# A change to a kernel

A Trainium2 kernel in raw Bass. Each change is traced through the code before it is run; then its result is given, and at the end why.

## The inputs

The reference program's inputs, by name, type and shape:

~~~text
x: float32 [2, 1024, 2048]
ctx_4096: float32 [2, 2048, 2048]
L0_xattn_x1_scale: float32 [1]
L0_xattn_x1_zp: float32 [1]
L0_xattn_x2_scale: float32 [1]
L0_xattn_x2_zp: float32 [1]
L0_ffn_weight: float32 [2048, 2048]
L0_ffn_bias: float32 [2048]
L0_ffn_centroids: float32 [64, 2048]
L0_ffn_assignments: int32 [2048]
~~~

## The kernel

This version passes the check below. Parts that the changes do not touch are left out, as marked.

~~~python
from contextlib import ExitStack
import concourse.bass as bass
from concourse import mybir
ALU = mybir.AluOpType
ACT = mybir.ActivationFunctionType
AX = mybir.AxisListType
F32 = mybir.dt.float32
F16 = mybir.dt.float16
BF16 = mybir.dt.bfloat16
U8 = mybir.dt.uint8
I32 = mybir.dt.int32
P = 128
EPS = 1e-5
# ... lines 14 to 19 left out
def bass_xattn_ffn(nc, x, xT, ctx_t, params, w_t, cent_t, bias_t, assign_b, out_t):
    M, D = x.shape
    B, NT, HALVES, _, KH, _ = ctx_t.shape
    NK = HALVES * KH
    MB = M // B
    C = cent_t.shape[2]
    G = 512
    MT = MB // P
    OT = w_t.shape[0]
    GB, GA = MB // G, M // G
    T_ALL = B * NT
    assert B == 2 and NK * P == D and NT * P == D and OT == NT and MT == 8 and GB == 2
    y_dram = nc.dram_tensor("y_spill", (NT, P, M), F32, kind="Internal").ap()
    with ExitStack() as ctx:
        def sb(name, shape, dt):
            return ctx.enter_context(nc.sbuf_tensor(name, shape, dt))
        def sem(name):
            return ctx.enter_context(nc.semaphore(name))
        XY = sb("XY", [P, NT, M], F32)
        XYh = XY[:, :, :].rearrange("p n m -> p (n m)").bitcast(F16).rearrange("p (n m) -> p n m", n=NT)
        R0 = sb("R0", [P, 2 * NK * MB], U8)
# ... lines 41 to 46 stand in the diff
        acc0 = sb("acc0", [P, MB], F32)
        ident = sb("ident", [P, P], F16)
        onesN = sb("onesN", [P, P], F32)
        ones16 = sb("ones16", [P, P], F16)
        par = sb("par", [P, 4], F32)
        cst = sb("cst", [P, 16], F32)
        flag = sb("flag", [P, 1], I32)
        dparts = sb("dparts", [P, 2, 3], BF16)
# ... lines 55 to 61 stand in the diff
        rsel = sb("rsel", [P, 2, OT], F32)
# ... lines 63 to 69 stand in the diff
        def xs(t):
            return XY[:, bass.ds(2 * (t % XR), 2), MB:2 * MB]
        def xs_part(t, c):
            return XY[:, 2 * (t % XR) + c // 2, MB + (c % 2) * G:MB + (c % 2) * G + G]
        def q1T(b, k):
            if b == 1:
                return q1T1[:, k, :]
            n, h = NT // 2 + k // 2, k % 2
            return XYh[:, n, 2 * MB + h * MB:2 * MB + (h + 1) * MB]
        lnv = RX[:, :].bitcast(F32).rearrange("p (s m) -> p s m", s=4)
        MR, TT, acc1 = lnv[:, 0, :], [lnv[:, 1, :], lnv[:, 2, :]], lnv[:, 3, :]
        accs = [acc0[:, :], acc1]
        w_f = [RC[:, :, :].rearrange("p s n -> p (s n)").bitcast(F32), R0[:, 0:4 * D].bitcast(F32)]
        w_hi = [R0[:, 4 * D + 4 * D * s:4 * D + 4 * D * s + 2 * D].bitcast(F16).rearrange("p (k o) -> p k o", k=NK)
                for s in range(2)]
        w_lo = [R0[:, 6 * D + 4 * D * s:6 * D + 4 * D * s + 2 * D].bitcast(F16).rearrange("p (k o) -> p k o", k=NK)
                for s in range(2)]
        r0_rest = 12 * D
# ... lines 88 to 93 left out
        asg_i = xq[0:C, 0:2 * G].bitcast(I32)
        asg_f, asg_n = acc0[0:C, 0:G], acc0[0:C, G:2 * G]
        t_out = [acc0[:, 0:G], acc0[:, G:2 * G]]
        diag = xq[:, :].rearrange("p (t m) -> p t m", m=P)
        sst = sb("sst", [P, 3, MT], F32)
        qsel = sb("qsel", [P, B * MT], F32)
        hmax = sb("hmax", [P, B, C], F16)
        hall = sb("hall", [P, C], F16)
        csel = sb("csel", [C, 1], F16)
        cidx = sb("cidx", [C, 1], F32)
        cidx_i = sb("cidx_i", [C, 1], I32)
        ps = [ctx.enter_context(nc.psum_tensor(f"ps{i}", [P, G], F32)) for i in range(8)]
        ps_t = [ps[4 + h][:, :].bitcast(F16).rearrange("p (k m) -> p k m", m=P) for h in range(2)]
        (x_in0, x_in1, c_in0, c_in1, par_in, xt_in0, xt_in1, misc_in, asg_in, cent_in, w_in0, w_in1, y_in0, y_in1,
         spilled0, spilled1, stored0, stored1) = [sem(n) for n in (
            "x_in0 x_in1 c_in0 c_in1 par_in xt_in0 xt_in1 misc_in asg_in cent_in w_in0 w_in1 y_in0 y_in1 "
            "spilled0 spilled1 stored0 stored1").split()]
# ... lines 111 to 120 stand in the diff
            "hi_ready lo_ready").split()]
        wmax_ready, wall_ready, wscale_step, wscale_ready, whi_ready, wlo_ready = [
            sem(n) for n in "wmax_ready wall_ready wscale_step wscale_ready whi_ready wlo_ready".split()]
        cmax_ready, call_ready, cscale_step, chi_ready, clo_ready = [
            sem(n) for n in "cmax_ready call_ready cscale_step chi_ready clo_ready".split()]
        (logit_ready, soft_step, shift_ready, exp_ready, hits_ready, count_ready, csel_ready, rows_ready, rsel_ready,
         diag_ready, qb_ready, qbc_ready, onehot_step) = [sem(n) for n in (
            "logit_ready soft_step shift_ready exp_ready hits_ready count_ready csel_ready rows_ready rsel_ready "
            "diag_ready qb_ready qbc_ready onehot_step").split()]
        waited = sem("waited")
        dense_ready, masked_ready, final_step, osc_ready = [
            sem(n) for n in "dense_ready masked_ready final_step osc_ready".split()]
        banks = [[0, 1, 4, 5], [2, 3, 6, 7]]
        def place(o, g):
# ... lines 135 to 140 stand in the diff
                eng.wait_ge(s, value)
        def apart(eng, value):
            if not isinstance(value, int):
                eng.sem_inc(waited)
        def col(n):
            return cst[:, n:n + 1]
        block = ctx.enter_context(nc.Block())
        @block.sync
        def _(sp):
            def load_x(t, s):
                wait(sp, u8_ready, t - XR + 1)
                apart(sp, t)
                wait(sp, x_in[s], 8 * (t - s))
                apart(sp, t)
# ... lines 155 to 192 stand in the diff
                load_ctx(NT + n + 1)
                load_xT(1, n + 1, 1 - p)
            with sp.Fori(0, NT // 2 - 1) as i:
# ... lines 196 to 202 stand in the diff
            sp.dma_start(w_f[1], w_t[1]).then_inc(w_in[1], 16)
            def load_w(o, s):
                wait(sp, wlo_ready, o - 1)
                sp.dma_start(w_f[s], w_t[o]).then_inc(w_in[s], 16)
            def load_y(o, s):
                sp.dma_start(yt[:, s, :], y_dram[o]).then_inc(y_in[s], 16)
            def store(o, s):
                wait(sp, final_step, 2 * GA * (o + 1))
                sp.dma_start(out_t[o], yt[:, s, :]).then_inc(stored[s], 16)
            wait(sp, lo_ready, T_ALL)
            for s in range(2):
                wait(sp, spilled[s], 16 * T_ALL // 2)
# ... lines 215 to 218 left out
            for s in range(2):
                store(s, s)
                wait(sp, stored[s], 16)
                load_y(2 + s, s)
            with sp.Fori(1, OT // 2 - 1) as j:
                for s in range(2):
# ... lines 225 to 227 left out
                    wait(sp, stored[s], 16 * (j + 1))
                    load_y(o + 2, s)
            store(OT - 2, 0)
            for g in range(GA):
                wait(sp, final_step, 2 * (GA * (OT - 1) + g + 1))
                sp.dma_start(out_t[OT - 1, :, g * G:(g + 1) * G], yt[:, 1, g * G:(g + 1) * G]).then_inc(stored[1], 16)
            wait(sp, stored[0], 16 * (OT // 2))
            wait(sp, stored[1], 16 * (OT // 2 - 1 + GA))
        @block.gpsimd
        def _(pool):
            pool.memset(ident[:, :], 0.0).then_inc(consts, 1)
            pool.wait_ge(consts, 1)
            pool.affine_select(out=ident[:, :], in_=ident[:, :], compare_op=ALU.not_equal, fill=1.0,
                               base=0, pattern=[[-1, P]], channel_multiplier=1).then_inc(consts, 1)
            pool.memset(onesN[:, :], 1.0 / D).then_inc(consts, 1)
            pool.memset(ones16[:, :], 1.0).then_inc(consts, 1)
            pool.iota(cidx_i[:, :], pattern=[[0, 1]], base=0, channel_multiplier=1).then_inc(consts, 1)
            pool.wait_ge(consts, 5)
            pool.tensor_copy(cidx[:, :], cidx_i[:, :]).then_inc(consts, 1)
            def over_partitions(o, s):
                wait(pool, wmax_ready, o + 1)
# ... lines 249 to 262 stand in the diff
                for s in range(2):
                    spill_y(1, 2 * i + s, s)
            over_partitions(0, 0)
            pool.wait_ge(cmax_ready, 1)
            pool.partition_all_reduce(wst[:, 2, 1:2], wst[:, 2, 0:1], P, bass.bass_isa.ReduceOp.max).then_inc(call_ready, 1)
            over_partitions(1, 1)
            pool.wait_ge(consts, 6)
            pool.wait_ge(attn_ready, T_ALL * GB)
            pool.wait_ge(varp_ready, GB)
            for h in range(D // G):
                part = slice(h * G, (h + 1) * G)
# ... lines 274 to 277 left out
                pool.tensor_scalar(asg_n, asg_f, 0.0, float(C), ALU.is_lt, ALU.mult).then_inc(onehot_step, 1)
                pool.wait_ge(onehot_step, 5 * h + 2)
                pool.tensor_tensor(asg_f, asg_f, asg_n, ALU.add).then_inc(onehot_step, 1)
                pool.wait_ge(onehot_step, 5 * h + 3)
                pool.tensor_scalar(asg_f, asg_f, 0.0, float(C - 1), ALU.max, ALU.min).then_inc(onehot_step, 1)
                pool.wait_ge(onehot_step, 5 * h + 4)
                pool.tensor_scalar(onehot[:, part], asg_f, cidx[:, 0:1], None, ALU.is_equal).then_inc(onehot_step, 1)
                pool.wait_ge(onehot_step, 5 * h + 5)
            with pool.Fori(1, OT // 2) as j:
                for s in range(2):
# ... lines 288 to 301 stand in the diff
                    apart(act, m)
                    if b == 0:
                        dst = XYh[:, NT // 2 + 4 * h:NT // 2 + 4 * h + 4, 2 * MB:4 * MB].rearrange(
                            "p n (h m) -> p n h m", h=2)[:, :, :, bass.ts(m, P)]
                        src = ps_t[h].rearrange("p (n h) m -> p n h m", h=2)
# ... lines 307 to 323 stand in the diff
                apart(act, j)
                act.activation(TT[s], XY[:, j, b * MB:(b + 1) * MB], ACT.Square).then_inc(sq_ready, 1)
            def high(b, j, s):
                wait(act, xn_ready, b * NT + j + 1)
                apart(act, j)
                act.activation(XYh[:, j, 2 * b * MB:(2 * b + 1) * MB], TT[s], ACT.Copy).then_inc(hi_ready, 1)
            def mean_rows(b):
                for g in range(GB):
                    wait(act, mean_ready, GB * b + g + 1)
                    act.activation(MR[:, g * G:(g + 1) * G], ps[4 + g][:, :], ACT.Copy).then_inc(mu_ready, 1)
# ... lines 334 to 364 stand in the diff
            step0(MT - 2, 0)
            step0(MT - 1, 1, last=True)
            place_q1T(1, 2 * MT - 1, MT - 1)
            mean_rows(0)
# ... lines 369 to 375 stand in the diff
            with act.Fori(1, NT // 4) as i:
                square0(i)
            std_rows(0)
# ... lines 379 to 389 stand in the diff
                wait(act, wscale_ready, o + 1)
                if isinstance(o, int) and o < 2:
                    act.wait_ge(attn_ready, T_ALL * GB)
                elif isinstance(o, int) and o < 4:
                    act.wait_ge(dense_ready, place(o - 2, GA - 1))
                else:
                    act.wait_ge(dense_ready, GA * (o - 1))
                act.activation(w_hi[s].rearrange("p k o -> p (k o)"), w_f[s], ACT.Identity,
                               scale=wst[:, s, 4:5]).then_inc(whi_ready, 1)
# ... lines 399 to 401 left out
            act.activation(c_hi, c_f, ACT.Identity, scale=wst[:, 2, 4:5]).then_inc(chi_ready, 1)
# ... lines 403 to 405 left out
            with act.Fori(3, NT // 2) as i:
# ... lines 407 to 412 left out
            for b in range(B):
                act.wait_ge(shift_ready, b + 1)
                act.activation(soft, soft, ACT.Exp, scale=wst[:, 2, 6:7]).then_inc(exp_ready, 1)
            for r in range(GA):
                act.wait_ge(qb_ready, r + 1)
                act.activation(q_bc[:, r * G:(r + 1) * G], ps[7 - r % 2][:, :], ACT.Copy).then_inc(qbc_ready, 1)
            def mask_rows(o, s):
                wait(act, osc_ready, o + 1)
                for g in range(GA):
# ... lines 422 to 424 left out
                    act.activation(t_out[g % 2], ps[banks[s][g]][:, :], ACT.Identity, scale=osc[:, s, :],
                                   bias=bcol(o)).then_inc(masked_ready, 1)
# ... lines 427 to 439 left out
        def _(dve):
# ... lines 441 to 445 left out
            dve.wait_ge(par_in, 16)
            for a, (s, z, inv, nzi, d) in enumerate(((0, 1, INV_S1, NZI1, D1), (2, 3, INV_S2, NZI2, D2))):
                link(dve.reciprocal(col(inv), par[:, s:s + 1]))
                link(dve.tensor_scalar(col(nzi), par[:, z:z + 1], ZMAX, -ZMAX, ALU.min, ALU.max))
                link(dve.tensor_scalar(col(nzi), col(nzi), ROUND, None, ALU.add))
                link(dve.tensor_scalar(col(nzi), col(nzi), ROUND, -1.0, ALU.subtract, ALU.mult))
                link(dve.scalar_tensor_tensor(out=col(d), in0=col(nzi), scalar=-1.0, in1=par[:, z:z + 1],
                                              op0=ALU.mult, op1=ALU.subtract))
                link(dve.tensor_copy(dres[:, a:a + 1], col(d)))
                for part in range(3):
                    link(dve.tensor_copy(dparts[:, a, part:part + 1], dres[:, a:a + 1]))
                    link(dve.tensor_tensor(dres[:, a:a + 1], dres[:, a:a + 1], dparts[:, a, part:part + 1], ALU.subtract))
            link(dve.tensor_tensor(col(S12), par[:, 0:1], par[:, 2:3], ALU.mult))
            link(dve.tensor_scalar(col(SCRATCH), col(D1), 0.0, None, ALU.not_equal))
            link(dve.tensor_scalar(col(SCRATCH + 1), col(D2), 0.0, None, ALU.not_equal))
            dve.tensor_tensor(flag[:, :], col(SCRATCH), col(SCRATCH + 1), ALU.add).then_inc(const_ready, 1)
            def stats(t, s):
                dve.wait_ge(x_in[s], 8 * (t - s) + 16)
                apart(dve, t)
                for c in range(4):
                    last = dve.bn_stats(bnst[:, s, c, :], xs_part(t, c))
                last.then_inc(stat_step, 1)
# ... lines 468 to 506 stand in the diff
                else:
                    dve.wait_ge(acc_ready, b * NT + n)
                    dve.tensor_tensor(accs[b], accs[b], yv, ALU.add).then_inc(acc_ready, 1)
            def centre(b, j, s):
                dve.wait_ge(spilled[s], 8 * (b * NT + j - s) + 16)
                v = XY[:, j, b * MB:(b + 1) * MB]
                dve.tensor_tensor(v, v, MR, ALU.subtract).then_inc(xc_ready, 1)
            def add_square(b, j, s):
                dve.wait_ge(sq_ready, b * NT + j + 1)
                if isinstance(j, int) and j == 0:
                    dve.tensor_copy(accs[b], TT[s]).then_inc(accv_ready, 1)
                else:
                    dve.wait_ge(accv_ready, b * NT + j)
                    dve.tensor_tensor(accs[b], accs[b], TT[s], ALU.add).then_inc(accv_ready, 1)
            def inverse_std(b):
                base = 4 * b
                for g in range(GB):
                    dve.wait_ge(varp_ready, GB * b + g + 1)
                    last = dve.tensor_scalar(MR[:, g * G:(g + 1) * G], ps[4 + g][:, :], EPS, None, ALU.add)
                last.then_inc(vt_ready, 1)
                dve.wait_ge(vroot_ready, b + 1)
                dve.reciprocal(TT[0], TT[0]).then_inc(r_step, 1)
                dve.wait_ge(r_step, base + 1)
                dve.tensor_tensor(TT[1], TT[0], TT[0], ALU.mult).then_inc(r_step, 1)
                dve.wait_ge(r_step, base + 2)
                dve.scalar_tensor_tensor(out=MR, in0=TT[1], scalar=-0.5, in1=MR, op0=ALU.mult, op1=ALU.mult).then_inc(r_step, 1)
                dve.wait_ge(r_step, base + 3)
                dve.scalar_tensor_tensor(out=MR, in0=MR, scalar=1.5, in1=TT[0], op0=ALU.add, op1=ALU.mult).then_inc(r_step, 1)
                dve.wait_ge(r_step, base + 4)
            def scale_rows(b, j, s):
                wait(dve, hi_ready, b * NT + j - 1)
                wait(dve, lo_ready, b * NT + j - 1)
                dve.scalar_tensor_tensor(out=TT[s], in0=XY[:, j, b * MB:(b + 1) * MB], scalar=XN_SCALE, in1=MR,
                                         op0=ALU.mult, op1=ALU.mult).then_inc(xn_ready, 1)
            def low(b, j, s):
# ... lines 542 to 577 stand in the diff
                    n = 2 * i + p
                    for s in range(2):
                        part(2 * j + p, s)
                    add_attention(1, n, p)
                    add_sum(1, n)
            def centre_part(jj, s):
                j = 2 * jj + s
                centre(0, j, s)
                if isinstance(j, int) and j == 0:
                    return
                add_square(0, j - 1, 1 - s)
            def scale_part(jj, s):
                j = 2 * jj + s
                scale_rows(0, j, s)
                if isinstance(j, int) and j == 0:
# ... lines 593 to 603 left out
            def scale_chain(slot, from_sem, count, step, base):
# ... lines 605 to 608 left out
                dve.tensor_scalar(wbits[:, slot, :], big.bitcast(I32), 0x7F800000, None, ALU.bitwise_and).then_inc(step, 1)
                dve.wait_ge(step, base + 2)
                e = wbits[:, slot, :].bitcast(F32)
                dve.reciprocal(inv_e, e).then_inc(step, 1)
# ... lines 613 to 615 left out
            def scale_w(o, s):
                inv_e, sc = scale_chain(s, wall_ready, o + 1, wscale_step, 3 * o)
                dve.tensor_scalar(sc, inv_e, SPLIT_TOP, None, ALU.mult).then_inc(wscale_ready, 1)
# ... lines 619 to 643 left out
            dve.tensor_scalar(sc, inv_e, SPLIT_TOP, None, ALU.mult).then_inc(cscale_step, 1)
            dve.wait_ge(cscale_step, 4)
            dve.tensor_scalar(wst[:, 2, 6:7], wst[:, 2, 5:6], 1.0 / TEMPERATURE, None, ALU.mult).then_inc(clo_ready, 1)
            low_w(0, 0)
            dve.wait_ge(chi_ready, 1)
            dve.scalar_tensor_tensor(out=c_lo, in0=c_f, scalar=sc, in1=c_hi, op0=ALU.mult, op1=ALU.subtract).then_inc(clo_ready, 1)
            dve.wait_ge(mu_ready, 2 * GB)
# ... lines 651 to 672 left out
            for b in range(B):
# ... lines 674 to 676 left out
                dve.tensor_tensor(sv, lg, wide(mx), ALU.subtract).then_inc(shift_ready, 1)
# ... lines 678 to 685 left out
            dve.wait_ge(onehot_step, 5 * (D // G))
            for t in range(B * MT):
                last = dve.tensor_scalar(diag[:, t, :], ident[:, :], qsel[:, t:t + 1], None, ALU.mult)
            last.then_inc(diag_ready, 1)
            dve.wait_ge(count_ready, 1)
            dve.tensor_scalar(csel[:, :], ps[6][0:C, 0:1], 0.0, None, ALU.is_gt).then_inc(csel_ready, 1)
            dve.wait_ge(misc_in, 16)
            dve.wait_ge(rows_ready, 1)
            dve.tensor_copy(rsel[:, 0, :], ps[6][:, 64:64 + OT]).then_inc(rsel_ready, 1)
            dve.wait_ge(rsel_ready, 1)
            dve.tensor_tensor(rsel[:, 1, :], rsel[:, 0, :], bias_sb[:, :], ALU.mult).then_inc(rsel_ready, 1)
            dve.wait_ge(rsel_ready, 2)
            dve.wait_ge(qbc_ready, GA)
            def out_scale(o, s):
# ... lines 700 to 702 left out
                dve.tensor_tensor(osc[:, s, :], wst[:, s, 5:6], r, ALU.mult).then_inc(osc_ready, 1)
            def finish(o, s):
                dve.wait_ge(y_in[s], 16 * (o // 2 + 1))
                for g in range(GA):
                    n = GA * o + g
                    dve.wait_ge(masked_ready, n + 1)
                    dve.tensor_tensor(t_out[g % 2], t_out[g % 2], q_bc[:, g * G:(g + 1) * G], ALU.mult).then_inc(final_step, 1)
                    dve.wait_ge(final_step, 2 * n + 1)
                    yv = yt[:, s, g * G:(g + 1) * G]
                    dve.tensor_tensor(yv, yv, t_out[g % 2], ALU.add).then_inc(final_step, 1)
# ... lines 713 to 721 left out
                finish_and_next(s, s)
            with dve.Fori(1, OT // 2 - 1) as j:
                for s in range(2):
                    finish_and_next(2 * j + s, s)
            for s in range(2):
# ... lines 727 to 785 stand in the diff
                with pe.If(fraction != 0):
                    part(True)
# ... lines 788 to 796 stand in the diff
                for t in range(MT):
                    acc = ps[6 + b][:, t * C:(t + 1) * C]
                    for k in range(NK):
                        hi = XYh[:, k, 2 * b * MB + t * P:2 * b * MB + (t + 1) * P]
                        lo = XYh[:, k, (2 * b + 1) * MB + t * P:(2 * b + 1) * MB + (t + 1) * P]
                        ch, cl = c_hi[:, k * C:(k + 1) * C], c_lo[:, k * C:(k + 1) * C]
                        pe.matmul(acc, hi, ch, start=(k == 0), stop=False)
                        pe.matmul(acc, hi, cl, start=False, stop=False)
                        last = pe.matmul(acc, lo, ch, start=False, stop=(k == NK - 1))
                last.then_inc(logit_ready, 1)
            def dense(s, g, follow=False):
                b, mg = g // GB, g % GB
                acc = ps[banks[s][g]][:, :]
                for k in range(NK):
                    if follow:
                        pe.wait_ge(lo_ready, NT + k + 1)
                    hi = XYh[:, k, 2 * b * MB + mg * G:2 * b * MB + (mg + 1) * G]
# ... lines 814 to 816 left out
                    last = pe.matmul(acc, w_lo[s][:, k, :], hi, start=False, stop=(k == NK - 1))
                last.then_inc(dense_ready, 1)
# ... lines 819 to 830 left out
            pe.matmul(ps[6][0:C, 0:1], hall[:, :], ones16[:, 0:1], start=True, stop=True).then_inc(count_ready, 1)
            pe.wait_ge(csel_ready, 1)
            pe.wait_ge(onehot_step, 5 * (D // G))
            for o in range(OT):
                last = pe.matmul(ps[6][:, 64 + o:65 + o], onehot[:, o * P:(o + 1) * P], csel[:, :], start=True, stop=True)
            last.then_inc(rows_ready, 1)
            pe.wait_ge(diag_ready, 1)
            pe.wait_ge(rsel_ready, 1)
            for r in range(GA):
                wait(pe, qbc_ready, r - 1)
                for c in range(G // P):
                    last = pe.matmul(ps[7 - r % 2][:, c * P:(c + 1) * P], ones16[:, :], diag[:, r * (G // P) + c, :],
                                     start=True, stop=True)
                last.then_inc(qb_ready, 1)
# ... lines 845 to 854 left out
def kernel(x, ctx_4096, L0_xattn_x1_scale, L0_xattn_x1_zp, L0_xattn_x2_scale, L0_xattn_x2_zp,
# ... lines 856 to 859 left out
    b, rows, d = x.shape
# ... lines 861 to 882 left out
~~~

## The check

Each version is built for the chip and then run in the instruction-level simulator with its race detector on. The run must end, and the outputs must be finite and agree with the reference within bounds. A version can fail by a data race, a semaphore race, a deadlock, NaN or inf, wrong values, a read of memory that it has not written, or a refusal by the build. The simulator fills memory that was never written with NaN and refuses most reads of bytes that still belong to an earlier tile. The race detector takes semaphore waits and drains, with what follows from them, as order. Queue order serves between TensorE's matmuls and transposes, except in the row-tile case below; on another engine it does not order a compute instruction's write after an earlier compute instruction's read, whatever the distance. It also counts as data races, when nothing orders them, two engines on one PSUM bank and 32-partition quadrant, reads included; two matmuls from different row tiles of one tiling mode into one bank and quadrant; and two Pool instructions in which different Q7 cores both read or both write the same 16 partitions, the cores being counted from each operand's start partition. A wait on an engine's compute instruction covers its earlier compute instructions. Most reads of SBUF or PSUM bytes last written under another tensor's name are refused, padding included.

## Change 1, to the kernel above

~~~diff
--- before.py
+++ after.py
@@ -41,6 +41,8 @@
         RX = sb("RX", [P, 2 * D * 4], U8)
         xu8 = sb("xu8", [P, D], U8)
         xq = sb("xq", [P, D], F16)
+        xu = [xu8[:, :], RX[:, 0:D]]
+        xqs = [xq[:, :], RX[:, 2 * D:4 * D].bitcast(F16)]
         RC = sb("RC", [P, 2, KH * P * 4], U8)
         cu8 = sb("cu8", [P, 2, KH * P], U8)
         RQ = sb("RQ", [P, 2 * NK * P * 2], U8)
@@ -55,7 +57,7 @@
         dres = sb("dres", [P, 2], F32)
         bnst = sb("bnst", [P, 2, 4, 6], F32)
         mv = sb("mv", [P, 2, 2], F32)
-        vst = sb("vst", [P, 2, 6], F32)
+        vst = sb("vst", [P, 4, 2], F32)
         bias_sb = sb("bias_sb", [P, OT], F32)
         wst = sb("wst", [P, 3, 8], F32)
         wbits = sb("wbits", [P, 3, 1], I32)
@@ -63,7 +65,9 @@
         osc = sb("osc", [P, 2, 1], F32)
         ctx_f = [RC[:, h, :].bitcast(F32).rearrange("p (k n) -> p k n", k=KH) for h in range(2)]
         cu = [cu8[:, h, :].rearrange("p (k n) -> p k n", k=KH) for h in range(2)]
-        q2 = RQ[:, :].bitcast(F16).rearrange("p (s k n) -> p s k n", s=2, k=NK)
+        q2_a = RQ[:, :].bitcast(F16).rearrange("p (s k n) -> p s k n", s=2, k=NK)
+        q2_b = RX[:, 2 * D * 2:].bitcast(F16).rearrange("p (s k n) -> p s k n", s=2, k=NK)
+        q2 = [q2_a[:, 0], q2_a[:, 1], q2_b[:, 0], q2_b[:, 1]]
         q1T1 = R0[:, :].bitcast(F16).rearrange("p (k m) -> p k m", k=NK)
         yt = RX[:, :].bitcast(F32).rearrange("p (s d) -> p s d", s=2)
         XR = 4
@@ -111,10 +115,11 @@
         x_in, c_in, w_in, y_in, stored = [x_in0, x_in1], [c_in0, c_in1], [w_in0, w_in1], [y_in0, y_in1], [stored0, stored1]
         xt_in, spilled = [xt_in0, xt_in1], [spilled0, spilled1]
         consts, const_step, const_ready = [sem(n) for n in "consts const_step const_ready".split()]
-        stat_step, var_ready, root_ready, rstd_step, norm_ready, u8_ready, xq_ready, tp_ready, q1_ready = [
-            sem(n) for n in "stat_step var_ready root_ready rstd_step norm_ready u8_ready xq_ready tp_ready q1_ready".split()]
-        cu8_ready, q2_ready, attn_ready, y_ready, acc_ready = [
-            sem(n) for n in "cu8_ready q2_ready attn_ready y_ready acc_ready".split()]
+        stat_step, var_ready, root_ready, rstd_step, inv_ready, norm_ready, u8_ready, xq_ready, tp_ready, q1_ready = [
+            sem(n) for n in "stat_step var_ready root_ready rstd_step inv_ready norm_ready u8_ready xq_ready tp_ready q1_ready".split()]
+        cu8_ready0, cu8_ready1, q2_ready, attn_ready, y_ready, acc_ready = [
+            sem(n) for n in "cu8_ready0 cu8_ready1 q2_ready attn_ready y_ready acc_ready".split()]
+        cu8_ready = [cu8_ready0, cu8_ready1]
         (mean_ready, mu_ready, xc_ready, sq_ready, accv_ready, varp_ready, vt_ready, vroot_ready, r_step, xn_ready, hi_ready,
          lo_ready) = [sem(n) for n in (
             "mean_ready mu_ready xc_ready sq_ready accv_ready varp_ready vt_ready vroot_ready r_step xn_ready "
@@ -135,6 +140,12 @@
             if isinstance(o, int) and o < 2:
                 return 1 + 2 * o + g if g < GB else 3 + 2 * o + g
             return GA * o + g + 1
+        PEEL = 4
+        assert MT == 2 * PEEL
+        def group_no(b, n, g):
+            if b == 0 and isinstance(n, int) and n < PEEL:
+                return PEEL * g + n + 1
+            return GB * (b * NT + n) + g + 1
         INV_S1, INV_S2, S12, NZI1, NZI2, D1, D2, SCRATCH = range(8)
         def wait(eng, s, value):
             if not (isinstance(value, int) and value <= 0):
@@ -155,38 +166,39 @@
                 sp.dma_start(xs(t), x[bass.ts(t, P), :].rearrange("p (h m) -> p h m", h=2)).then_inc(x_in[s], 16)
             def load_ctx(T):
                 for h in range(2):
-                    wait(sp, cu8_ready, 2 * T - 1 + h)
+                    wait(sp, cu8_ready[h], T)
                     sp.dma_start(ctx_f[h], ctx_all[T, h]).then_inc(c_in[h], 16)
             ctx_all = ctx_t.rearrange("b n h p k m -> (b n) h p k m")
             xT_v = xT.rearrange("(n p) m -> n p m", p=P)
             def load_xT(b, n, s):
+                wait(sp, xt_in[s], 8 * (b * NT + n - s))
+                apart(sp, n)
                 sp.dma_start(XY[:, n, b * MB:(b + 1) * MB], xT_v[n, :, b * MB:(b + 1) * MB]).then_inc(xt_in[s], 16)
             sp.dma_start(par[:, :], params).then_inc(par_in, 16)
-            load_x(0, 0)
-            load_x(1, 1)
-            load_ctx(0)
-            load_xT(0, 0, 0)
-            with sp.Fori(1, XR // 2) as j:
-                for s in range(2):
-                    load_x(2 * j + s, s)
-            with sp.Fori(XR // 2, MT // 2) as j:
-                for s in range(2):
-                    load_x(2 * j + s, s)
+            for j in range(PEEL):
+                load_x(2 * j, 0)
+                load_x(2 * j + 1, 1)
+                load_ctx(j)
+            for n in range(PEEL):
+                load_xT(0, n, n % 2)
             load_x(MT, 0)
+            load_x(MT + 1, 1)
             sp.dma_start(bias_sb[:, :], bias_t).then_inc(misc_in, 16)
-            def feed0(i, s, last=False):
-                for p in range(2):
-                    n = 2 * i + p
-                    load_ctx(n + 1)
-                    if p == 0 and not last:
-                        load_x(MT + i + 1, 1 - s)
-                    if not (last and p == 1):
-                        load_xT(0, n + 1, 1 - p)
-            with sp.Fori(0, MT // 2 - 1) as j:
+            def feed0(i, s, rows=True, last=False):
+                for p in range(1 if last else 2):
+                    load_ctx(2 * i + 2 + p)
+                if rows:
+                    load_x(MT + i + 2, s)
+                if not last:
+                    for p in range(2):
+                        load_xT(0, 2 * i + 2 + p, p)
+            load_x(MT + 2, 0)
+            feed0(1, 1)
+            with sp.Fori(1, MT // 2 - 1) as j:
                 for s in range(2):
                     feed0(2 * j + s, s)
-            feed0(MT - 2, 0)
-            feed0(MT - 1, 1, last=True)
+            feed0(MT - 2, 0, rows=False)
+            feed0(MT - 1, 1, rows=False, last=True)
             wait(sp, attn_ready, NT * GB)
             load_xT(1, 0, 0)
             def feed1(n, p):
@@ -196,7 +208,8 @@
                 for p in range(2):
                     feed1(2 * i + p, p)
             feed1(NT - 2, 0)
-            wait(sp, cu8_ready, 2 * T_ALL)
+            for h in range(2):
+                wait(sp, cu8_ready[h], T_ALL)
             sp.dma_start(w_f[0], w_t[0]).then_inc(w_in[0], 16)
             wait(sp, attn_ready, T_ALL * GB)
             sp.dma_start(c_f, cent_t.rearrange("p k c -> p (k c)")).then_inc(cent_in, 16)
@@ -249,14 +262,14 @@
                 apart(pool, o)
                 pool.partition_all_reduce(wst[:, s, 1:2], wst[:, s, 0:1], P, bass.bass_isa.ReduceOp.max).then_inc(wall_ready, 1)
             def spill_y(b, n, s):
-                wait(pool, y_ready, (b * NT + n + 1) * GB)
+                wait(pool, y_ready, group_no(b, n, GB - 1))
                 apart(pool, n)
                 wait(pool, spilled[s], 8 * (b * NT + n - s))
                 apart(pool, n)
                 pool.dma_start(y_dram[n, :, b * MB:(b + 1) * MB], XY[:, n, b * MB:(b + 1) * MB]).then_inc(spilled[s], 16)
-            for s in range(2):
-                spill_y(0, s, s)
-            with pool.Fori(1, NT // 2) as i:
+            for n in range(PEEL):
+                spill_y(0, n, n % 2)
+            with pool.Fori(PEEL // 2, NT // 2) as i:
                 for s in range(2):
                     spill_y(0, 2 * i + s, s)
             with pool.Fori(0, NT // 2) as i:
@@ -288,14 +301,14 @@
                     over_partitions(2 * j + s, s)
         @block.scalar
         def _(act):
-            def root(t, s):
-                wait(act, var_ready, t + 1)
-                act.activation(vst[:, s, 1:2], vst[:, s, 0:1], ACT.Sqrt).then_inc(root_ready, 1)
+            def root(t, s, tiles=1):
+                wait(act, var_ready, t + tiles)
+                act.activation(vst[:, 1, s:s + tiles], vst[:, 0, s:s + tiles], ACT.Sqrt).then_inc(root_ready, tiles)
             def to_u8(t, s):
                 wait(act, norm_ready, t + 1)
-                wait(act, xq_ready, t)
+                wait(act, xq_ready, t - 1)
                 apart(act, t)
-                act.activation(xu8[:, :].rearrange("p (h m) -> p h m", h=2), xs(t), ACT.Identity, bias=par[:, 1:2]).then_inc(u8_ready, 1)
+                act.activation(xu[s].rearrange("p (h m) -> p h m", h=2), xs(t), ACT.Identity, bias=par[:, 1:2]).then_inc(u8_ready, 1)
             def place_q1T(b, t, m):
                 for h in range(2):
                     wait(act, tp_ready, 2 * t + h + 1)
@@ -307,17 +320,17 @@
                     else:
                         dst, src = q1T1[:, 8 * h:8 * h + 8, bass.ts(m, P)], ps_t[h]
                     act.activation(dst, src, ACT.Copy).then_inc(q1_ready, 1)
-            def dequant_ctx(T, p):
+            def dequant_ctx(T, slot, free):
                 for h in range(2):
-                    wait(act, cu8_ready, 2 * T + h + 1)
+                    wait(act, cu8_ready[h], T + 1)
                     if h == 0:
-                        wait(act, attn_ready, (T - 1) * GB)
-                    act.activation(q2[:, p, KH * h:KH * (h + 1), :], cu[h], ACT.Identity, bias=col(NZI2)).then_inc(q2_ready, 1)
-            def quant_ctx(T):
-                for h in range(2):
+                        wait(act, attn_ready, free)
+                    act.activation(q2[slot][:, KH * h:KH * (h + 1), :], cu[h], ACT.Identity, bias=col(NZI2)).then_inc(q2_ready, 1)
+            def quant_ctx(T, halves=(0, 1)):
+                for h in halves:
                     act.wait_ge(c_in[h], 16 * (T + 1))
                     wait(act, q2_ready, 2 * T - 1 + h)
-                    act.activation(cu[h], ctx_f[h], ACT.Identity, scale=col(INV_S2), bias=par[:, 3:4]).then_inc(cu8_ready, 1)
+                    act.activation(cu[h], ctx_f[h], ACT.Identity, scale=col(INV_S2), bias=par[:, 3:4]).then_inc(cu8_ready[h], 1)
             def square(b, j, s):
                 wait(act, xc_ready, b * NT + j + 1)
                 wait(act, accv_ready, b * NT + j - 1)
@@ -334,31 +347,31 @@
             def std_rows(b):
                 wait(act, vt_ready, b + 1)
                 act.activation(TT[0], MR, ACT.Sqrt).then_inc(vroot_ready, 1)
+            act.wait_ge(par_in, 16)
             act.wait_ge(const_ready, 1)
-            root(0, 0)
-            root(1, 1)
-            to_u8(0, 0)
-            dequant_ctx(0, 0)
-            def rows(t, s):
-                root(t + 1, 1 - s)
-                to_u8(t, s)
-                place_q1T(0, t - 1, t - 1)
-            rows(1, 1)
-            with act.Fori(1, MT // 2) as j:
-                for s in range(2):
-                    rows(2 * j + s, s)
-            def step0(i, s, last=False):
+            for j in range(PEEL):
+                root(2 * j, 0, 2)
+                quant_ctx(j, halves=(1,))
+                to_u8(2 * j, 0)
+                to_u8(2 * j + 1, 1)
+                dequant_ctx(j, j, 0)
+                place_q1T(0, 2 * j, 2 * j)
+                place_q1T(0, 2 * j + 1, 2 * j + 1)
+            def step0(i, s, last=False, peeled=False):
                 if not last:
                     root(MT + i + 1, 1 - s)
                 to_u8(MT + i, s)
-                if isinstance(i, int) and i == 0:
-                    place_q1T(0, MT - 1, MT - 1)
-                else:
-                    place_q1T(1, MT + i - 1, i - 1)
-                dequant_ctx(2 * i + 1, 1)
-                dequant_ctx(2 * i + 2, 0)
-            for s in range(2):
-                step0(s, s)
+                for p in range(2):
+                    if not (last and p == 1):
+                        T = 2 * i + 2 + p
+                        quant_ctx(T, halves=(1,))
+                        dequant_ctx(T, (2 * s + 2 + p) % 4, group_no(0, T - 4, 1) + (not peeled))
+                    if p == 0:
+                        place_q1T(1, MT + i - 1, i - 1)
+            root(MT, 0)
+            root(MT + 1, 1)
+            to_u8(MT, 0)
+            step0(1, 1, peeled=True)
             with act.Fori(1, MT // 2 - 1) as j:
                 for s in range(2):
                     step0(2 * j + s, s)
@@ -369,7 +382,7 @@
             def square0(i):
                 for p in range(2):
                     quant_ctx(NT + 2 * i + p + 1)
-                    dequant_ctx(NT + 2 * i + p + 1, 1 - p)
+                    dequant_ctx(NT + 2 * i + p + 1, 1 - p, GB * (NT + 2 * i + p))
                     for s in range(2):
                         square(0, 4 * i + 2 * p + s, s)
             square0(0)
@@ -379,11 +392,11 @@
             with act.Fori(0, NT // 4 - 1) as i:
                 for p in range(2):
                     quant_ctx(NT + NT // 2 + 2 * i + p + 1)
-                    dequant_ctx(NT + NT // 2 + 2 * i + p + 1, 1 - p)
+                    dequant_ctx(NT + NT // 2 + 2 * i + p + 1, 1 - p, GB * (NT + NT // 2 + 2 * i + p))
                     for s in range(2):
                         high(0, 4 * i + 2 * p + s, s)
             quant_ctx(T_ALL - 1)
-            dequant_ctx(T_ALL - 1, 1)
+            dequant_ctx(T_ALL - 1, 1, GB * (T_ALL - 2))
             for s in range(4):
                 high(0, NT - 4 + s, s % 2)
             def high_w(o, s):
@@ -468,39 +481,44 @@
                 dve.wait_ge(stat_step, 2 * t + 1)
                 apart(dve, t)
                 dve.bn_aggr(mv[:, s, :], bnst[:, s, :, :].rearrange("p a b -> p (a b)")).then_inc(stat_step, 1)
-                dve.wait_ge(stat_step, 2 * t + 2)
-                dve.tensor_scalar(vst[:, s, 0:1], mv[:, s, 1:2], EPS, None, ALU.add).then_inc(var_ready, 1)
-            def normalise(t, s):
-                v, r, y, a = [vst[:, s, n:n + 1] for n in range(4)]
-                dve.wait_ge(root_ready, t + 1)
-                dve.reciprocal(y, r).then_inc(rstd_step, 1)
-                dve.wait_ge(rstd_step, 4 * t + 1)
-                dve.scalar_tensor_tensor(out=a, in0=y, scalar=v, in1=y, op0=ALU.mult, op1=ALU.mult).then_inc(rstd_step, 1)
-                dve.wait_ge(rstd_step, 4 * t + 2)
-                dve.tensor_scalar(a, a, -0.5, 1.5, ALU.mult, ALU.add).then_inc(rstd_step, 1)
-                dve.wait_ge(rstd_step, 4 * t + 3)
-                dve.scalar_tensor_tensor(out=a, in0=a, scalar=y, in1=col(INV_S1), op0=ALU.mult, op1=ALU.mult).then_inc(rstd_step, 1)
-                dve.wait_ge(rstd_step, 4 * t + 4)
-                dve.tensor_scalar(xs(t), xs(t), mv[:, s, 0:1], a, ALU.subtract, ALU.mult).then_inc(norm_ready, 1)
-            def to_f16(t):
+            def variance(t, s, tiles=1):
+                dve.wait_ge(stat_step, 2 * (t + tiles))
+                dve.tensor_scalar(vst[:, 0, s:s + tiles], mv[:, s:s + tiles, 1], EPS, None, ALU.add).then_inc(var_ready, tiles)
+            def inverse_root(t, s, tiles=1):
+                v, r, y, a = [vst[:, n, s:s + tiles] for n in range(4)]
+                dve.wait_ge(root_ready, t + tiles)
+                dve.reciprocal(y, r).then_inc(rstd_step, tiles)
+                dve.wait_ge(rstd_step, 4 * t + tiles)
+                dve.tensor_tensor(a, y, y, ALU.mult).then_inc(rstd_step, tiles)
+                dve.wait_ge(rstd_step, 4 * t + 2 * tiles)
+                dve.scalar_tensor_tensor(out=a, in0=a, scalar=-0.5, in1=v, op0=ALU.mult, op1=ALU.mult).then_inc(rstd_step, tiles)
+                dve.wait_ge(rstd_step, 4 * t + 3 * tiles)
+                dve.scalar_tensor_tensor(out=a, in0=a, scalar=1.5, in1=y, op0=ALU.add, op1=ALU.mult).then_inc(rstd_step, tiles)
+                dve.wait_ge(rstd_step, 4 * t + 4 * tiles)
+                dve.tensor_scalar(a, a, col(INV_S1), None, ALU.mult).then_inc(inv_ready, tiles)
+            def normalise(t, s, tiles=1):
+                dve.wait_ge(inv_ready, t + tiles)
+                dve.tensor_scalar(xs(t), xs(t), mv[:, s, 0:1], vst[:, 3, s:s + 1], ALU.subtract, ALU.mult).then_inc(norm_ready, 1)
+            def to_f16(t, s):
                 dve.wait_ge(u8_ready, t + 1)
-                wait(dve, tp_ready, 2 * t)
-                dve.tensor_scalar(xq[:, :], xu8[:, :], col(NZI1), None, ALU.add).then_inc(xq_ready, 1)
+                wait(dve, tp_ready, 2 * t - 2)
+                dve.tensor_scalar(xqs[s], xu[s], col(NZI1), None, ALU.add).then_inc(xq_ready, 1)
             def quant_ctx(T):
-                for h in range(2):
-                    dve.wait_ge(c_in[h], 16 * (T + 1))
-                    wait(dve, q2_ready, 2 * T - 1 + h)
-                    dve.tensor_scalar(cu[h], ctx_f[h], col(INV_S2), par[:, 3:4], ALU.mult, ALU.add).then_inc(cu8_ready, 1)
+                dve.wait_ge(c_in[0], 16 * (T + 1))
+                wait(dve, q2_ready, 2 * T - 1)
+                dve.tensor_scalar(cu[0], ctx_f[0], col(INV_S2), par[:, 3:4], ALU.mult, ALU.add).then_inc(cu8_ready[0], 1)
+            def add_group(b, n, g, bank, p):
+                dve.wait_ge(attn_ready, group_no(b, n, g))
+                if g == 0:
+                    dve.wait_ge(xt_in[p], 8 * (b * NT + n - p) + 16)
+                yv = XY[:, n, b * MB + g * G:b * MB + (g + 1) * G]
+                dve.scalar_tensor_tensor(out=yv, in0=ps[bank][:, :], scalar=col(S12), in1=yv,
+                                         op0=ALU.mult, op1=ALU.add).then_inc(y_ready, 1)
             def add_attention(b, n, p):
                 for g in range(GB):
-                    dve.wait_ge(attn_ready, GB * (b * NT + n) + g + 1)
-                    if g == 0:
-                        dve.wait_ge(xt_in[p], 8 * (b * NT + n - p) + 16)
-                    yv = XY[:, n, b * MB + g * G:b * MB + (g + 1) * G]
-                    dve.scalar_tensor_tensor(out=yv, in0=ps[2 * p + g][:, :], scalar=col(S12), in1=yv,
-                                             op0=ALU.mult, op1=ALU.add).then_inc(y_ready, 1)
+                    add_group(b, n, g, 2 * p + g, p)
             def add_sum(b, n):
-                dve.wait_ge(y_ready, GB * (b * NT + n + 1))
+                dve.wait_ge(y_ready, group_no(b, n, GB - 1))
                 yv = XY[:, n, b * MB:(b + 1) * MB]
                 if isinstance(n, int) and n == 0:
                     dve.tensor_copy(accs[b], yv).then_inc(acc_ready, 1)
@@ -542,36 +560,56 @@
                 dve.wait_ge(hi_ready, b * NT + j + 1)
                 dve.tensor_tensor(XYh[:, j, (2 * b + 1) * MB:(2 * b + 2) * MB], TT[s],
                                   XYh[:, j, 2 * b * MB:(2 * b + 1) * MB], ALU.subtract).then_inc(lo_ready, 1)
-            stats(0, 0)
-            stats(1, 1)
-            normalise(0, 0)
-            quant_ctx(0)
-            def rows(t, s):
-                stats(t + 1, 1 - s)
-                to_f16(t - 1)
-                normalise(t, s)
-            rows(1, 1)
-            with dve.Fori(1, MT // 2) as j:
-                for s in range(2):
-                    rows(2 * j + s, s)
+            for j in range(PEEL):
+                t = 2 * j
+                stats(t, 0)
+                stats(t + 1, 1)
+                variance(t, 0, 2)
+                quant_ctx(j)
+                inverse_root(t, 0, 2)
+                normalise(t, 0, 2)
+                normalise(t + 1, 1)
+                to_f16(t, 0)
+                to_f16(t + 1, 1)
+            for n in range(PEEL):
+                add_group(0, n, 0, n, n % 2)
+            for s in range(2):
+                stats(MT + s, s)
+                variance(MT + s, s)
+            inverse_root(MT, 0)
+            normalise(MT, 0)
             def step0(i, s, last=False):
                 if not last:
                     stats(MT + i + 1, 1 - s)
-                to_f16(MT + i - 1)
+                    variance(MT + i + 1, 1 - s)
+                to_f16(MT + i - 1, 1 - s)
+                inverse_root(MT + i, s)
                 normalise(MT + i, s)
                 for p in range(2):
                     n = 2 * i + p
-                    quant_ctx(n + 1)
+                    if not (last and p == 1):
+                        quant_ctx(n + 2)
                     add_attention(0, n, p)
                     add_sum(0, n)
-            for s in range(2):
-                step0(s, s)
+                    if last and p == 0:
+                        to_f16(2 * MT - 1, 1)
+            for n in range(2):
+                add_group(0, n, 1, n, n)
+                add_sum(0, n)
+            stats(MT + 2, 0)
+            variance(MT + 2, 0)
+            to_f16(MT, 0)
+            inverse_root(MT + 1, 1)
+            normalise(MT + 1, 1)
+            for n in range(2, PEEL):
+                quant_ctx(n + 2)
+                add_group(0, n, 1, n, n - 2)
+                add_sum(0, n)
             with dve.Fori(1, MT // 2 - 1) as j:
                 for s in range(2):
                     step0(2 * j + s, s)
             step0(MT - 2, 0)
             step0(MT - 1, 1, last=True)
-            to_f16(2 * MT - 1)
             dve.wait_ge(mu_ready, GB)
             def half1(i, j, part):
                 for p in range(2):
@@ -727,59 +765,79 @@
                 finish_and_next(OT - 2 + s, s, more=False)
         @block.tensor
         def _(pe):
-            def transposes(t):
+            def transposes(t, s):
                 pe.wait_ge(xq_ready, t + 1)
                 for h in range(2):
                     wait(pe, q1_ready, 2 * t - 1 + h)
                     for k in range(8):
-                        last = pe.transpose(ps_t[h][:, k, :], xq[:, (8 * h + k) * P:(8 * h + k + 1) * P], ident[:, :])
+                        last = pe.transpose(ps_t[h][:, k, :], xqs[s][:, (8 * h + k) * P:(8 * h + k + 1) * P], ident[:, :])
                     last.then_inc(tp_ready, 1)
-            def attention(b, n, p, frac):
+            def group(b, n, g, slot, bank, frac):
+                acc, qt = ps[bank][:, :], q2[slot]
+                if frac:
+                    for k in range(NK):
+                        qm = q1T(b, k)[:, g * G:(g + 1) * G]
+                        for c in range(3):
+                            one = dparts[:, 0, c:c + 1].to_broadcast([P, G])
+                            two = dparts[:, 1, c:c + 1].to_broadcast([P, P])
+                            pe.matmul(acc, qt[:, k, :], one, start=(k == 0 and c == 0), stop=False)
+                            pe.matmul(acc, two, qm, start=False, stop=False)
+                            for e in range(3):
+                                pe.matmul(acc, dparts[:, 1, e:e + 1].to_broadcast([P, P]), one, start=False, stop=False)
+                for k in range(NK):
+                    last = pe.matmul(acc, qt[:, k, :], q1T(b, k)[:, g * G:(g + 1) * G],
+                                     start=(k == 0 and not frac), stop=(k == NK - 1))
+                last.then_inc(attn_ready, 1)
+            def attention(b, n, p, slot, frac, between=None):
                 T = b * NT + n
                 pe.wait_ge(q2_ready, 2 * T + 2)
                 for g in range(GB):
                     wait(pe, y_ready, GB * (T - 2) + g + 1)
-                    acc = ps[2 * p + g][:, :]
-                    if frac:
-                        for k in range(NK):
-                            qm = q1T(b, k)[:, g * G:(g + 1) * G]
-                            for c in range(3):
-                                one = dparts[:, 0, c:c + 1].to_broadcast([P, G])
-                                two = dparts[:, 1, c:c + 1].to_broadcast([P, P])
-                                pe.matmul(acc, q2[:, p, k, :], one, start=(k == 0 and c == 0), stop=False)
-                                pe.matmul(acc, two, qm, start=False, stop=False)
-                                for e in range(3):
-                                    pe.matmul(acc, dparts[:, 1, e:e + 1].to_broadcast([P, P]), one, start=False, stop=False)
-                    for k in range(NK):
-                        last = pe.matmul(acc, q2[:, p, k, :], q1T(b, k)[:, g * G:(g + 1) * G],
-                                         start=(k == 0 and not frac), stop=(k == NK - 1))
-                    last.then_inc(attn_ready, 1)
+                    group(b, n, g, slot, 2 * p + g, frac)
+                    if g == 0 and between:
+                        between()
             def mean(b, done, s, count):
                 for g in range(GB):
                     if g == 0:
                         pe.wait_ge(done, count)
                     pe.matmul(ps[4 + g][:, :], onesN[:, :], accs[b][:, g * G:(g + 1) * G], start=True, stop=True).then_inc(s, 1)
             pe.wait_ge(consts, 4)
-            for t in range(MT - 1):
-                transposes(t)
+            for t in range(PEEL):
+                transposes(t, t % 2)
             def batch0(frac):
-                def step0(i):
-                    transposes(MT - 1 + i)
-                    if isinstance(i, int) and i == 0:
-                        pe.wait_ge(q1_ready, 2 * MT)
-                    attention(0, 2 * i, 0, frac)
-                    attention(0, 2 * i + 1, 1, frac)
-                step0(0)
-                with pe.Fori(1, MT) as i:
-                    step0(i)
+                for n in range(PEEL):
+                    if n == 0:
+                        pe.wait_ge(q1_ready, 2 * PEEL)
+                    pe.wait_ge(q2_ready, 2 * n + 2)
+                    group(0, n, 0, n, n, frac)
+                    transposes(PEEL + n, n % 2)
+                pe.wait_ge(q1_ready, 2 * MT)
+                for n in range(PEEL):
+                    pe.wait_ge(y_ready, n + 1)
+                    group(0, n, 1, n, n, frac)
+                    if n == 1:
+                        transposes(MT, 0)
+                def step0(i, s, last=False):
+                    attention(0, 2 * i, 0, 2 * s, frac)
+                    transposes(MT + i - 1, 1 - s)
+                    attention(0, 2 * i + 1, 1, 2 * s + 1, frac,
+                              between=(lambda: transposes(2 * MT - 1, 1)) if last else None)
+                with pe.Fori(1, MT // 2 - 1) as j:
+                    for s in range(2):
+                        step0(2 * j + s, s)
+                step0(MT - 2, 0)
+                step0(MT - 1, 1, last=True)
             def batch1(frac):
-                with pe.Fori(0, NT // 4) as i:
+                pe.wait_ge(q1_ready, 4 * MT)
+                attention(1, 0, 0, 0, frac, between=lambda: mean(0, acc_ready, mean_ready, NT))
+                attention(1, 1, 1, 1, frac)
+                with pe.Fori(1, NT // 4) as i:
                     for p in range(2):
-                        attention(1, 2 * i + p, p, frac)
+                        attention(1, 2 * i + p, p, p, frac)
                 mean(0, accv_ready, varp_ready, NT)
                 with pe.Fori(NT // 4, NT // 2) as i:
                     for p in range(2):
-                        attention(1, 2 * i + p, p, frac)
+                        attention(1, 2 * i + p, p, p, frac)
             pe.wait_ge(const_ready, 1)
             fraction = pe.value_load(flag[0:1, 0:1], min_val=0, max_val=2)
             def either(part):
@@ -788,9 +846,6 @@
                 with pe.Else():
                     part(False)
             either(batch0)
-            transposes(2 * MT - 1)
-            pe.wait_ge(q1_ready, 4 * MT)
-            mean(0, acc_ready, mean_ready, NT)
             either(batch1)
             mean(1, acc_ready, mean_ready, 2 * NT)
             def logits(b):
~~~

### Trace

1. Hunks in order.
- Buffers: xu and xqs get second copies in RX; vst becomes [P,4,2]; q2 becomes four slots, two of them in RX.
- Semaphores: inv_ready is new, cu8_ready splits by half; group_no numbers groups out of order for n<4.
- SP: four peeled pairs of x loads with ctx loads, feed0 reshaped, load_xT waits on xt_in.
- Pool: spills peeled.
- ACT: two-tile root, ctx half 1 in batch 0, slots and `free` counts, new place_q1T order.
- DVE: variance/inverse_root/normalise split, add_group.
- PE: group(), peeled batch0 over banks 0-3, transposes woven in, mean(0) moved inside attention(1,0).

2. RX bytes. D=2048, so RX is 16384 bytes. xu[1] is 0..2047, xqs[1] 4096..8191, and q2_b 8192..16383 holds 2·16·128 f16 = 8192 bytes. They are disjoint. Overlaps with the later `lnv` views are MR/xu[1], TT[0]/xqs[1], TT[1]/q2[2], acc1/q2[3]. MR is first written in mean_rows(0), behind mean_ready, which PE issues after transposes(15) and every batch 0 group. TT is written by square behind xc_ready, and centre sits behind `dve.wait_ge(mu_ready, GB)`. acc1 is written in add_sum(1,0), after attn_ready passed batch 0. All views carry the name RX. vst shrinks from 12 to 8 floats, so space is no issue.

3. Double buffers xu, xqs. to_u8(t) waits xq_ready t-1, which is to_f16(t-2): the same slot. to_f16(t) waits tp_ready 2t-2, which is both halves of transposes(t-2). Parities: DVE step0 i=2, s=0 does to_f16(9,1); PE does transposes(9,1); the last is to_f16(15,1) with transposes(15,1). They agree.

4. Statistics. With tiles=2, t=0: var 2, root 2, rstd waits 2,4,6,8, inv 2. At t=2 the rstd waits are 10,12,14,16 against base 8. Singles at t=8: base 32, waits 33..36. The algebra is (−0.5·y²·v+1.5)·y·INV_S1, as before. Could bn_aggr of t+2 overwrite mv while normalise(t) reads it? It waits stat_step 2t'+1 from a bn_stats issued after normalise, and that wait covers earlier DVE work. Could the new `a` overwrite one normalise still reads? In step0(i) normalise(MT+i-2) is known complete through to_f16(MT+i-2) in the previous step, whose u8_ready follows norm_ready. vst[0] is rewritten after root_ready and rstd waits; vst[1] by ACT after var_ready, which DVE raises past its rstd wait.

5. Increments of 2: `.then_inc(var_ready, tiles)`. The Trainium skill says DMA semaphores must go by 16 and compute ones by 1, without naming a refusal of 2 on a compute instruction. The thresholds themselves are consistent; the builder's view stays a small risk. The operands, [P,2] with step 2 in mv and all in SBUF, are plain.

6. Group numbers. PE emits g=0 for n=0..3 (attn 1..4), then g=1 (5..8); group_no gives 4g+n+1. DVE adds in the same order, so y_ready is 1..4 then 5..8. group(0,n,1) waits y_ready n+1: bank n was drained. attention(0,4) waits y 5 and 6 for banks 0 and 1, which group(0,0,1) and (0,1,1) freed; n=5 waits 7 and 8 for banks 2 and 3. From n=4 the plain formula gives 9. Spills of n<4 use 5+n.

7. q2 slots. T=4 and 5 go to slots 0 and 1 with free 5 and 6, exactly the g=1 reads of n=0 and 1. In Fori i=2: T=6 into slot 2, non-integer n=2 gives 6, +1 is 7, the true number; T=7 gives 9, where 8 would suffice. Does 9 deadlock? It is attention(0,4) g=0, whose T=4 operand is already made. Middle, i=5: T=12 into slot 0 waits 2·8+2+1=19, past n=8. Last, T=16 into slot 0 waits 27, past T=12's 26. T=17 into slot 1 waits 32. PE reads slot 2s, then 2s+1: n=4→0, 7→3, 14→2, 15→3; batch 1 uses p. Matching.

8. ctx halves. DVE quantises half 0 for T=0..3, 4, 5, then 6..16; ACT half 1 over the same range; ACT takes both from 17. Is cu8_ready0 changing hands racy? dequant(16) on ACT waited for 17 first, so ACT's increments follow all of DVE's. load_ctx(T) waits cu8_ready[h] T, and c_in thresholds are 16(T+1) with one load in flight per half. Rewriting cu[h] waits q2_ready 2T-1+h, the dequant of T-1.

9. Loads. x: 0..7, 8, 9, 10, then 11 in feed0(1), 12..15 in i=2..5: sixteen. Slot reuse waits u8_ready t-3. xT: 0..3, then 4,5 through 14,15; waits on xt_in equal 16 per earlier same-parity load. load_xT(1,0) waits 128 = 8 loads. Writing XY rows 0..7 of the second half comes after attn 32, which follows transposes(15).

10. First trips for a deadlock. PE transposes 0..3, then waits q1_ready 8, reached by ACT j=0,1. group(0,1) needs q2_ready 4, done by then; transposes(4) needs to_f16(4). group(0,2) needs dequant(2), ahead of place 4 on ACT. transposes(5) half 0 needs q1 9 from place 4. After q1_ready 16, transposes(8) sits behind attn 6; DVE does adds for attn 5 and 6, stats(10), then to_f16(8); x 10 needs u8_ready 7. ACT dequant(4) needs cu8_ready0 5, from DVE's quant_ctx(4), behind normalise(9), which needs root(9), already issued. feed0(1) supplies ctx 4 before that. No cycle.

11. Middle, step i. ACT: dequant(2i+2) needs attn 4i-1, from the previous PE step; place(MT+i-1) needs transposes after attention(0,2i), whose q2 exists; then dequant(2i+3) needs 4i+1, attention(0,2i) g=0. DVE's to_f16(MT+i-1) comes first in its step. Progress holds. Last: transposes(15) runs after g=0 of n=15; DVE to_f16(15) follows add_attention(14); q1 30 comes from place 14 in ACT's p=0 half.

12. Moved mean. PE waits q1_ready 32 before batch 1, so ACT's reads of banks 4 and 5 are over. attention(1,0) needs q2_ready 34 = dequant(16), which ACT did before mean_rows(0). acc_ready 16 needs nothing later. mean_ready frees ACT, then square0 supplies T=17 to attention(1,1). The wait `pe.wait_ge(done, count)` cannot block in a ring.

13. Weighing. No count or overlap failed. The riskiest new access is acc1/TT over q2_b, closed by attn_ready and `dve.wait_ge(mu_ready, GB)`. The residual doubts are increments of 2 and adding a bool to a loop expression. A pass is expected.

Verdict before the run: it passes the check (chance of passing: 85 in 100).

### Result

The version passed the check.

## Why change 1 passed

A near version failed with a semaphore race:

~~~text
SemaphoreRace: DVE (I-1799) waits for semaphore $105 xt_in0 >= 16, which can be met by SP (I-85) (incremented it to 16) and also by SP (I-87) (incremented it to 32): on hardware the wait may pass after either.
~~~

From that version to this one:

~~~diff
--- before.py
+++ after.py
@@ -172,4 +172,6 @@
             xT_v = xT.rearrange("(n p) m -> n p m", p=P)
             def load_xT(b, n, s):
+                wait(sp, xt_in[s], 8 * (b * NT + n - s))
+                apart(sp, n)
                 sp.dma_start(XY[:, n, b * MB:(b + 1) * MB], xT_v[n, :, b * MB:(b + 1) * MB]).then_inc(xt_in[s], 16)
             sp.dma_start(par[:, :], params).then_inc(par_in, 16)
~~~

Batch 0's first four x^T tiles now go out back to back: `load_xT(0, n, n % 2)` runs for n = 0 to 3 with no `load_ctx` between them. Tiles 0 and 2 both count on `xt_in0`, tiles 1 and 3 on `xt_in1`.

`add_group` waits for `8 * (b * NT + n - p) + 16`, which is 16 for tile 0. Without a guard, tile 2's load can be in flight beside tile 0's, so its increments can help reach 16. The message says this: the DVE wait can be met by I-85 (to 16) and I-87 (to 32), likely tiles 0 and 2.

The first of the two added lines, `wait(sp, xt_in[s], 8 * (b * NT + n - s))`, makes SP wait for 16 before issuing tile 2 (s = 0) or tile 3 (s = 1), and in general for every earlier load of that parity.

The rule comes from the message and from the Trainium skill's DMA page: two DMAs in flight on one semaphore can pass a wait before the earlier one has landed, and only the full count means landed. By that page the near version's hazard is real on trn2; not run there.

The earlier kernel had no such wait. It spread these loads among `load_ctx` and `load_x` waits; the printed lines do not show exactly what satisfied the detector.

The trace in hindsight. The forecast was right. Step 9 holds the deciding fact, "waits on xt_in equal 16 per earlier same-parity load", but only as a count: the trace never asked what two same-parity loads in flight would do to the DVE wait for 16, and its last step names the q2_b overlap as the riskiest place instead. Recounted: tiles 2 and 3 wait for 16, and `load_xT(1, 0, 0)` for 128. One clause of step 11 is inexact: `to_f16` of tile MT+i-1 does not come first in DVE's step, since `stats` and `variance` of tile MT+i+1 stand ahead of it in every step but the last; no ring follows, because that x load, with the ctx loads ahead of it, waits only for work of earlier steps, `u8_ready` MT+i-2 among it. The pass settles the two doubts left in step 13: a compute increment of 2 builds and runs in the simulator, and so does `+ (not peeled)` on a loop expression. On a chip, neither was run.

To carry over. When a change peels DMA loads so that two on one semaphore can be issued without a pause, and a consumer waits for the earlier one without the next, check that the next is ordered after the earlier load's full count or after the consumer's wait for it, as the consumer's threshold alone cannot tell them apart.
